# A change to a kernel

A Trainium2 kernel in raw Bass for eight cores. Each change is traced through the code before it is run; then its result is given, and at the end why.

## The inputs

From the reference program:

~~~python
kernel_name = 'mk_prb_d2_jaxref_r4_139f95'
~~~

The reference program's inputs, by name, type and shape, before any split over the cores:

~~~text
L0_attn_x: float32 [4, 1024, 256]
L0_attn_W_qkv: float32 [256, 768]
L0_attn_b_qkv: float32 [768]
L0_attn_W_out: float32 [256, 256]
L0_attn_b_out: float32 [256]
L0_ffn_Wq: float32 [256, 256]
L0_ffn_routers: float32 [255, 256]
L0_ffn_leaf_keys: float32 [256, 256]
L0_ffn_leaf_values: float32 [256, 256]
L0_ffn_Wout_w: float32 [256, 256]
L0_ffn_Wout_b: float32 [256]
L1_attn_W_kqv: float32 [256, 768]
L1_attn_b_kqv: float32 [768]
L1_attn_W_o: float32 [256, 256]
L1_attn_b_o: float32 [256]
L1_ffn_router_w: float32 [256, 8]
L1_ffn_gate_w: float32 [8, 256, 256]
L1_ffn_up_w: float32 [8, 256, 256]
L1_ffn_down_w: float32 [8, 256, 256]
L1_ffn_shared_gate_w: float32 [256, 512]
L1_ffn_shared_up_w: float32 [256, 512]
L1_ffn_shared_down_w: float32 [512, 256]
~~~

## The kernel

This version passes the check below. Parts that the changes do not touch are left out, as marked.

~~~python
from contextlib import ExitStack
import concourse.bass as bass
from concourse import mybir
F32 = mybir.dt.float32
BF16 = mybir.dt.bfloat16
F32R = mybir.dt.float32r
ACT = mybir.ActivationFunctionType
ALU = mybir.AluOpType
AX = mybir.AxisListType
P = 128
B, T, D = 4, 1024, 256
CORES = 8
PER_SEQ = CORES // B
TB = T // P
OWN = TB // PER_SEQ
C = OWN * P
KD = D // P
H, DK = 16, 16
NODE, DEPTH = 255, 8
E, ES = 8, 2
EA = E + ES
# ... lines 22 to 26 left out
G4 = 4
NG = H // G4
RUNS = [(3, 0, 0), (2, 0, 1), (1, 0, 2)]
PART_AT = ((0, 1, 2), (2, 1, 0))
ROWS = sum(n for n, _, _ in RUNS) * DK
MAXR = 3
TG = 8
GT = P // TG
Q4 = 4
UT = P // Q4
CH = 2
# ... lines 38 to 44 stand in the diff
ROWS_1 = ADDED + 3 * DK
PAIRS = G4 // 2
KQ_UNITS = [(0, 0), (2, 0), (0, 1), (1, 0), (3, 0), (1, 1)]
A_UNITS = [(p, s, i, part) for p in range(PAIRS) for i in range(OWN) for part in range((2 * (i + 1) * P + C - 1) // C) for s in range(2)]
NU = len(A_UNITS)
NQ = 2 * EA
# ... lines 51 to 60 left out
        self.eng, self.sem, self.n = eng, sem, 0
    def did(self, instruction):
        instruction.then_inc(self.sem, 1)
        self.n += 1
        self.eng.wait_ge(self.sem, self.n)
def spread(main, other):
    merged, k = [], 0
    for i, item in enumerate(main):
        merged += [item] * (item is not None)
        upto = len(other) * (i + 1) // len(main)
        merged += other[k:upto]
        k = upto
    return merged
# ... lines 74 to 78 left out
    order = []
    def of(kind, j, quads=False):
# ... lines 81 to 114 left out
    order = []
# ... lines 116 to 127 left out
def keys_order():
    order = [e for u in range(len(KQ_UNITS)) for e in [("KQ", 0, u)] + [("KS", 0, u - 1)] * (u > 0)]
    order += [("V", 0, 0), ("KS", 0, len(KQ_UNITS) - 1)]
    return order + [("V", 0, j) for j in range(1, TB)]
def find_max(g):
    order, of_pair = [], NU // PAIRS
    for u in range(NU):
        p, k = divmod(u, of_pair)
        order.append(("A", g, u))
        if k == 3 and p > 0:
            order.append(("NT", g, p - 1))
        if k == of_pair - 1:
            order.append(("N", g, p))
    return order + [("NT", g, PAIRS - 1)]
LEAD = 8
OUTPUT = [[("O1", 0, 0), ("O2", 0, 0)], [], [("O3", 0, 0)], [("O4", 0, n) for n in range(OWN)]]
LOAD = (45, 45, 36, 36, 25, 25, 15, 15)
def attention_order():
# ... lines 146 to 152 stand in the diff
        cut = [len(found) * m // 4 for m in range(5)]
        main = [(e, *steps[k + 1]) for e in ("S0", "S1") if k + 1 < len(steps)] + [("PV", g, t)]
        to = order if g < NG - 1 else end
# ... lines 156 to 165 left out
def orders():
    first = range(CH)
    enter = lambda tiles: [(e, 0, j) for e in ("norm0", "turn0") for j in tiles]
    low = lambda tiles: [("low0", 0, j) for j in tiles]
# ... lines 170 to 178 left out
    rest = [e for i in range(OWN + 2, TB + 3) for event in slot(i)
            for e in [event] + [None] * (3 if i > TB and event[0] in ("ctx0", "clow0", "add0", "norm1", "turn1") else 0)]
    cut = rest.index(("low1", 0, OWN - 1)) + 7
# ... lines 182 to 189 stand in the diff
LAST_READ = {"turn0": "xlow_ready", "qk0": "qk_whole", "vg0": "tanh_done", "max0": "m0_maxed", "negT0": "nr0_ready",
# ... lines 191 to 197 left out
    bank, before, last = {}, {}, {}
    for part, ring in ((ALONE, BANKS_ALONE), (BESIDE, BANKS_BESIDE), (LAST, BANKS_LAST), (END, BANKS_END)):
        turn = 0
        for event in part:
# ... lines 202 to 209 left out
BANK, BANK_BEFORE = share_banks()
def build(nc, x, rows, w_qkv, b_qkv, w_out, b_out0, wq, routersT, leafT, woutT, wout_b, w_kqv, b_kqv, b_cols, w_o,
          b_o, router_w, w_gate, w_up, w_down, out):
    ctx = ExitStack()
    with ctx:
        def sb(name, shape, dt=F32):
            return ctx.enter_context(nc.sbuf_tensor(name, shape, dt))
        xs = sb("xs", [P, TB, D])
        w1_r = sb("w1_r", [P, 2, KD, 3 * D], F32R)
# ... lines 219 to 229 stand in the diff
        ident2 = sb("ident2", [P, 2, P], BF16)
        mask_q = sb("mask_q", [P, 2, P], BF16)
# ... lines 232 to 236 left out
        var = sb("var", [P, 2 * TB])
        rstd = sb("rstd", [P, 2 * TB])
# ... lines 239 to 245 stand in the diff
        ns = sb("ns", [P, G4, OWN, MAXR], BF16)
        rc = sb("rc", [P, NG, OWN, G4])
# ... lines 248 to 255 left out
        base = nc.sbuf_base
        arena = sb("arena", [P, AREA])
        free, pieces = [0], []
        def take(shape, dt=F32, rows=P):
            words = 1
            for n in shape:
                words *= n
            if dt == BF16:
                words //= 2
            pieces.append(nc.alloc_sbuf_tensor_at(f"piece{len(pieces)}", [rows, *shape], dt, offset=base + 4 * free[0]))
            free[0] += (words + 7) // 8 * 8
            assert free[0] <= AREA, free[0]
            return pieces[-1][(slice(None),) * (1 + len(shape))]
        w0_r = take([2, KD, 3 * D], F32R)
        rq_r, wout_r, lw_r = (take([2, KD, D], F32R) for _ in range(3))
        KS0, QS0 = [take([CH, Q4, H, UT], BF16)], [take([CH, Q4, H, UT], BF16)]
# ... lines 272 to 282 stand in the diff
        leaf = [take([D // 2, 2]) for _ in range(2)]
        xn = [take([D]) for _ in range(2)]
        experts_at = free[0]
        free[0] = 0
        partsK = take([KD, 2, T], F32R)
# ... lines 288 to 293 stand in the diff
        ww = [take([2, KD, 3 * FF], F32R) for _ in range(WW)]
        raw = [take([KD, 3 * FF]) for _ in range(2)]
# ... lines 296 to 303 left out
        free[0] = staging_at
        wout_s, wo_s = (take([KD, D]) for _ in range(2))
        wq_s, rT_s, lT_s, wwT_s = (take([KD, D]) for _ in range(4))
        w0_s = take([KD, 3 * D])
        free[0] = end_at - KD * 3 * D
        w1_s = take([KD, 3 * D])
        free[0] = experts_at + (WW - 1) * 2 * KD * 3 * FF
        braw = take([5 * D], rows=1)
        blow = take([4 * D], F32R, rows=1)
        free[0] = hidden_at
        KS0.append(take([CH, Q4, H, UT], BF16))
        QS0.append(take([CH, Q4, H, UT], BF16))
        assert free[0] <= end_at - KD * 3 * D
        free[0] = experts_at
        KS += [take([PAIRS, T], F32R) for _ in range(2)]
        QS += [take([PAIRS, C], F32R) for _ in range(2)]
        PT = [take([G4, C]) for _ in range(2)]
        ctxN = take([OWN, D])
        CA = take([C])
        cT = [take([2, C], F32R) for _ in range(KD)]
        YT = take([KD, C])
# ... lines 325 to 332 stand in the diff
        scr_own = nc.dram_tensor("scr_own", (2, TG, UT), BF16).ap()
# ... lines 334 to 336 left out
        rows_k0, rows_q0 = scr_own[0], scr_own[1]
# ... lines 338 to 354 stand in the diff
            "y_evac yT_done y_added stored").split()}
        stack_0, stack = [s[f"stacked{j}"] for j in range(TB)], [s[f"stack{g}"] for g in range(NG)]
        raw_loaded, cb_loaded = [s["raw0"], s["raw1"]], [s["cb0"], s["cb1"]]
        v0_stored, v0_loaded = [s["v0_stored0"], s["v0_stored1"]], [s["v0_loaded0"], s["v0_loaded1"]]
        c0_stored, c0_loaded = [s["c0_stored0"], s["c0_stored1"]], [s["c0_loaded0"], s["c0_loaded1"]]
        def bank_reads(event):
            return [(s[LAST_READ[kind]], g * PER_GROUP.get(kind, 0) + n + 1) for kind, g, n in BANK_BEFORE.get(event, ())]
# ... lines 362 to 368 stand in the diff
            j, b = divmod(u, Q4)
# ... lines 370 to 372 left out
        def scores(stack_, p, s_, at, n):
            return stack_[HALF * s_:HALF * s_ + ROWS_1, p, at:at + n]
# ... lines 375 to 381 stand in the diff
        @block.sync
        def _(sp):
            xv = x.rearrange("(n p) d -> p n d", p=P)
            wv = lambda w: w.rearrange("(k p) n -> p k n", p=P)
            row = lambda a: a.rearrange("(o n) -> o n", o=1)
            def load_expert(e):
                if e >= 2:
                    sp.wait_ge(s["elow_done"], e - 1)
                for o, w in enumerate((w_gate, w_up, w_down)):
                    sp.dma_start(raw[e % 2][:, :, o * FF:(o + 1) * FF], wv(w[e])).then_inc(raw_loaded[e % 2], 16)
            def load_runs(dst, keys, part, sem):
                at = 0
# ... lines 394 to 414 stand in the diff
                    ch, side = divmod(n, 2)
# ... lines 416 to 421 stand in the diff
                    sp.wait_ge(s["partsq_stored"], 16 * (ch + 1))
                    sp.wait_ge(s["partsk_stored"], 16 * (ch + 1))
                    if ch == 1:
                        sp.wait_ge(s["low_done"], 2)
                    elif ch > 1:
                        sp.wait_ge(s["e0_scored"], Q4 * (LAST_IN_PLACE[n] + 1))
# ... lines 428 to 449 stand in the diff
                        sp.dma_start(dst, wv(src)).then_inc(s["w_loaded"], 16)
                elif kind == "wload":
                    load_expert(n)
                elif kind == "routeT":
                    sp.wait_ge(s["cmbT_ready"], 1)
                    sp.dma_start(scr_cmb, cT8).then_inc(s["cmb_stored"], 16)
                elif kind == "KS" and n % 3 == 2:
                    m = n // 3
# ... lines 458 to 463 stand in the diff
            sp.wait_ge(s["stored"], OWN * 16)
        @block.gpsimd
        def _(pool):
            G = nc.gpsimd
            step = Steps(pool, s["p_step"])
# ... lines 469 to 473 left out
            def power(at, n, count):
                pool.wait_ge(s["var_ready"], count)
                G.tensor_tensor(rstd[:, at:at + n], var[:, at:at + n], half[:, 0:n], ALU.pow).then_inc(s["rstd_ready"], 1)
# ... lines 477 to 488 stand in the diff
            for side in range(2):
                for tile, compare, fill, sign in ((mask_q, ALU.is_ge, NEG, 1), (mask_k, ALU.is_ge, NEG, -1), (ident2, ALU.not_equal, 1.0, 1)):
                    to = tile[HALF * side:HALF * (side + 1), :, :]
                    step.did(G.affine_select(out=to, in_=to, compare_op=compare, fill=fill, base=0,
# ... lines 493 to 503 stand in the diff
                pool.wait_ge(s["gate_ready"], j + 1)
                G.tensor_tensor(tree[0][:, 0:1], one[:, :], g[:, 0:1], ALU.subtract)
                step.did(G.tensor_tensor(tree[0][:, 1:2], one[:, :], g[:, 0:1], ALU.mult))
                for l in range(1, DEPTH):
# ... lines 508 to 515 left out
                    else:
# ... lines 517 to 525 stand in the diff
                    pool.wait_ge(s["ehigh_done"], n + 1)
                    G.tensor_tensor(ww[n % WW][:, 1, :, :], raw[n % 2], ww[n % WW][:, 0, :, :].bitcast(F32),
                                    ALU.subtract).then_inc(s["elow_done"], 1)
                elif kind == "M":
# ... lines 530 to 533 left out
                    else:
# ... lines 535 to 537 left out
                        G.tensor_tensor(h, h, cb[r % 2], ALU.mult).then_inc(s["hf_ready"], 1)
                elif kind == "X":
                    pool.wait_ge(s["hhigh_ready"], n + 1)
# ... lines 541 to 564 stand in the diff
            step = Steps(dve, s["d_step"])
            def low(to, whole, high):
                return V.tensor_tensor(to, whole, high.bitcast(F32), ALU.subtract)
            def variances(tile0, at, n):
                for j in range(n):
                    i = V.bn_stats(st[:, at + j, :], xs[:, tile0 + j, :])
                step.did(i)
                for j in range(n):
                    i = V.bn_aggr(mv[:, at + j, :], st[:, at + j, :])
                step.did(i)
# ... lines 575 to 584 stand in the diff
                step.did(V.tensor_scalar(to[0], nm_, -1.0, None, ALU.mult))
                step.did(V.scalar_tensor_tensor(rest, nm_, -1.0, to[0], ALU.mult, ALU.subtract))
                step.did(V.tensor_copy(to[1], rest))
                return V.tensor_tensor(to[2], rest, to[1], ALU.subtract)
# ... lines 589 to 605 left out
            for kind, g, n in ORDER:
                event = (kind, g, n)
                if kind == "stats0":
# ... lines 609 to 615 stand in the diff
                elif kind == "low0":
# ... lines 617 to 619 left out
                elif kind == "split0":
# ... lines 621 to 623 left out
                    whole = XF0[side].rearrange("p j c k t -> p (j c) (k t)")
                    step.did(V.tensor_tensor(whole, whole, to[0], ALU.subtract))
                    step.did(V.tensor_copy(to[1], whole))
                    V.tensor_tensor(to[2], whole, to[1], ALU.subtract).then_inc(s["split_ready"], 1)
# ... lines 628 to 645 stand in the diff
                    j, b = divmod(n, Q4)
                    dve.wait_ge(s["m0_scored"], n + 1)
                    V.tensor_reduce(nm0[:, :].rearrange("p (c b) -> p c b", b=Q4)[:, :, b], in_quads(PS[:, BANK[event], :]),
                                    AX.X, ALU.max).then_inc(s["m0_maxed"], 1)
                elif kind == "neg0":
# ... lines 651 to 662 stand in the diff
                        last = low(token_order(clT[n % 2][:, 1, k, :]), by_quarter(k), token_order(clT[n % 2][:, 0, k, :]))
# ... lines 664 to 668 left out
                elif kind == "add0":
                    dve.wait_ge(s["out_done"], n + 1)
                    V.tensor_tensor(xs[:, n, :], PS[:, BANK["out0", 0, n], 0:D], xs[:, n, :], ALU.add).then_inc(s["x2_done"], 1)
                elif kind == "stats1":
# ... lines 673 to 679 stand in the diff
                elif kind == "low1":
# ... lines 681 to 742 left out
        def _(act):
# ... lines 744 to 749 left out
            for kind, g, n in ORDER:
# ... lines 751 to 754 left out
                elif kind == "qk0":
                    ch, side = divmod(n, 2)
# ... lines 757 to 767 left out
                    act.wait_ge(s["qk_whole"], n + 1)
# ... lines 769 to 777 stand in the diff
                    A.copy(lw_r[:, 0, :, :], PS[:, 2:4, 0:D]).then_inc(s["high_done"], 1)
                elif kind == "weights0" and n == 3:
                    act.wait_ge(s["w_loaded"], 4 * 16)
# ... lines 781 to 783 left out
                elif kind == "vg0":
# ... lines 785 to 792 left out
                    A.activation(gates[:, 0:NODE], gates[:, 0:NODE], ACT.Copy, scale=0.5, bias=0.5).then_inc(s["gate_ready"], 1)
                elif kind == "negT0":
# ... lines 795 to 801 stand in the diff
                        act.wait_ge(s["c0_done"], j)
                    act.wait_ge(s["e0_scored"], n + 1)
                    A.activation(PT0[b], in_quads(PS[:, BANK[event], :]), ACT.Exp, scale=SCALE).then_inc(s["e0_ready"], 1)
# ... lines 805 to 815 stand in the diff
                        act.wait_ge(s["out_done"], n - 1)
# ... lines 817 to 859 left out
                        spread_weights(r + 2)
# ... lines 861 to 866 stand in the diff
                    if n == 0:
                        act.wait_ge(s["x2_done"], TB)
# ... lines 869 to 901 left out
        def _(pe):
# ... lines 903 to 914 left out
            for kind, g, n in ORDER:
# ... lines 916 to 940 left out
                elif kind == "vg0":
# ... lines 942 to 948 left out
                    three(PS[:, BANK[event], D:2 * D], lambda a, k: tile[:, a, k, :], lambda z, k: rq_r[:, z, k, :],
# ... lines 950 to 956 stand in the diff
                    last.then_inc(s["m0_scored"], 1)
                elif kind == "negT0":
# ... lines 959 to 965 stand in the diff
                    if b == 0:
                        pe.wait_ge(s["nr0_ready"], j + 1)
                    if n == 0:
                        pe.wait_ge(s["pick_ready"], 1)
# ... lines 970 to 976 stand in the diff
                    pe.wait_ge(v0_loaded[n % 2], 16 * (n // 2 + 1))
# ... lines 978 to 1045 left out
                          lambda z, k: w1_r[:, z, k, 2 * D:3 * D], False).then_inc(s["v_done"], 1)
                elif kind == "A":
# ... lines 1048 to 1054 stand in the diff
                    last = M.matmul(PS[:, BANK[event], 0:w], scores(QS[g], p, side, i * P, P), scores(KS[g], p, side, part * C, w),
                                    start=True, stop=not masked)
                    for which in range(2 * masked):
                        last = masked_tile(PS[:, BANK[event], own:own + P], side, mask_q, which)
                    last.then_inc(s["a_scored"], 1)
                elif kind == "NT":
                    pe.wait_ge(s["ns_ready"], g * PAIRS + n + 1)
# ... lines 1062 to 1066 left out
                elif kind in ("S0", "S1"):
                    p, q0 = int(kind[1]), n // 2 * P
                    if n == 0:
                        pe.wait_ge(s["nr_ready"], g * PAIRS + p + 1)
                        if g == 0 and p == 0:
                            pe.wait_ge(s["hs_ready"], NQ)
                            pe.wait_ge(s["y_evac"], 1)
                    if 2 * (g * TB + n) + p >= 2:
                        pe.wait_ge(s["p_ready"], 2 * (g * TB + n) + p - 1)
                    own = n % 2 == 0
                    for side in range(2):
                        last = M.matmul(PS[:, 2 * p + side, 0:C - q0], scores(KS[g], p, side, n * P, P), scores(QS[g], p, side, q0, C - q0),
                                        start=True, stop=not own)
                    for which in range(2 * own):
                        for side in range(2):
                            last = masked_tile(PS[:, 2 * p + side, 0:P], side, mask_k, which)
                    last.then_inc(s["s_scored"], 1)
                elif kind == "PV":
                    q0 = n // 2 * P
# ... lines 1086 to 1159 left out
    whole = np.empty((B, OWN, PER_SEQ, P, D), np.float32)
# ... lines 1161 to 1164 left out
~~~

## The check

Each version is built for the chip and then run in the instruction-level simulator with its race detector on. The run must end, and the outputs must be finite and agree with the reference within bounds. A version can fail by a data race, a semaphore race, a deadlock, NaN or inf, wrong values, a read of memory that it has not written, or a refusal by the build. The simulator fills memory that was never written with NaN and refuses most reads of bytes that still belong to an earlier tile.

## Change 1, to the kernel above

~~~diff
--- before.py
+++ after.py
@@ -38,7 +38,7 @@
 NCH = TB // CH
 CT_ = CH * P
 ROWS_0 = ROWS + TG
-MX0, MX = 64, GT * MAXR
+MX = GT * MAXR
 HALF = P // 2
 ADDED = MAXR + OWN
 RUNS_Q, RUNS_K = ((0, 2), (2, 1)), ((0, 1), (1, 2))
@@ -146,7 +146,7 @@
     steps = [(g, t) for g in range(NG) for t in range(TB)]
     maxima = [e for g in range(1, NG) for e in find_max(g)]
     per_group, at = len(maxima) // (NG - 1), LEAD
-    order, end = [("S0", 0, 0), ("S1", 0, 0)] + [("YT", 0, j) for j in range(OWN)], []
+    order, end = [("round", 0, 2), ("round", 0, 3), ("S0", 0, 0), ("S1", 0, 0)] + [("YT", 0, j) for j in range(OWN)], []
     for k, (g, t) in enumerate(steps):
         upto = min(len(maxima), LEAD + per_group * g + per_group * sum(LOAD[:t + 1]) // sum(LOAD))
         found, at = maxima[at:upto], max(at, upto)
@@ -182,8 +182,9 @@
     alone += rest[:cut] + [("logits", 0, 0)]
     beside = rest[cut:]
     experts, end = expert_order(), 5
-    lead = find_max(1)[:LEAD]
-    beside = spread(beside + keys_order() + find_max(0), experts[:-end]) + spread(lead, experts[-end:])
+    lead, first_max = find_max(1)[:LEAD], find_max(0)
+    first_max.insert(len(first_max) // 2, ("round", 0, 1))
+    beside = spread(beside + keys_order() + [("round", 0, 0)] + first_max, experts[:-end]) + spread(lead, experts[-end:])
     return alone, beside, *attention_order()
 ALONE, BESIDE, LAST, END = orders()
 ORDER = ALONE + BESIDE + LAST + END
@@ -219,11 +220,10 @@
         wo_r = sb("wo_r", [P, 2, KD, D], F32R)
         rw_r = sb("rw_r", [P, 2, KD, E], F32R)
         rw_s = sb("rw_s", [P, KD, E])
-        pick_at = nc.sbuf_base
-        pick = sb("pick", [P, GT, P], BF16)[MX0:MX0 + MX, :, :]
-        bias_r = nc.alloc_sbuf_tensor_at("bias_r", [2, 4 * D], F32R, offset=pick_at)
+        pick = sb("pick", [P, GT], BF16)
+        bias_r = sb("bias_r", [P, 4 * D], F32R)
         BV0, BOUT, BV, BO = 0, D, 2 * D, 3 * D
-        ones_r = sb("ones_r", [2, P], F32R)
+        ones_r = sb("ones_r", [P, P], F32R)
         bcols = sb("bcols", [P, 4 * KD])
         ident = sb("ident", [P, P])
         identb = sb("identb", [P, P], BF16)
@@ -239,7 +239,7 @@
         xb = sb("xb", [P, 2, 2, KD, C], F32R)
         nm0 = sb("nm0", [P, GT])
         nr0 = sb("nr0", [P, GT])
-        ns0 = sb("ns0", [P, GT, MAXR], BF16)
+        ns0 = sb("ns0", [P, P], BF16)
         nmp = sb("nmp", [P, G4, OWN, 2])
         nm = sb("nm", [P, G4, OWN])
         nmr = sb("nmr", [P, G4, OWN])
@@ -272,11 +272,11 @@
         XF0 = [take([CH, Q4, KD, UT]) for _ in range(2)]
         parts0 = [take([CH, Q4, 3, KD, UT], BF16) for _ in range(2)]
         V0 = [take([GT, 32]) for _ in range(2)]
-        nrT = [take([P], BF16)[MX0:MX0 + MX, :] for _ in range(2)]
+        nrT = [take([P], BF16) for _ in range(2)]
         Vt = [take([H, DK]) for _ in range(2)]
         PT0 = [take([Q4, P]) for _ in range(Q4)]
         CA0 = take([H, P // Q4])
-        cS = take([Q4, 2, KD, P // Q4])
+        cS = take([Q4, KD + 1, P // Q4])
         clT = [take([2, 4, P], F32R) for _ in range(2)]
         gates = take([D])
         tree = [take([2 ** l]) for l in range(1, DEPTH)]
@@ -288,6 +288,7 @@
         partsQ = take([KD, 2, C], F32R)
         KS = [take([PAIRS, T], F32R) for _ in range(2)]
         QS = [take([PAIRS, C], F32R) for _ in range(2)]
+        stage_k, stage_q = take([PAIRS, T]), take([PAIRS, C])
         vaug = take([TB, H, 32])
         assert free[0] <= experts_at
         free[0] = experts_at
@@ -325,8 +326,8 @@
         assert free[0] <= end_at
         PS = ctx.enter_context(nc.psum_tensor("PS", [P, 8, C], F32))
         scr_qk0 = nc.dram_tensor("scr_qk0", (NCH, 2, CH, Q4, 3, DK, H // KD, KD, UT), BF16).ap()
-        scr_v0 = nc.dram_tensor("scr_v0", (TB, H, TG, GT, DK), F32).ap()
-        scr_c0 = nc.dram_tensor("scr_c0", (TB, Q4, 2 * KD, DK // KD, H, P // Q4), F32).ap()
+        scr_v0 = nc.dram_tensor("scr_v0", (2, H, TG, GT, 2 * DK), F32).ap()
+        scr_c0 = nc.dram_tensor("scr_c0", (TB, Q4, KD + 1, DK // KD, H, P // Q4), F32).ap()
         scr_k = nc.dram_tensor("scr_k", (KD, 2, DK, H // KD, T), F32).ap()
         scr_q = nc.dram_tensor("scr_q", (KD, 2, DK, H // KD, C), F32).ap()
         scr_cmb = nc.dram_tensor("scr_cmb", (E, C), F32).ap()
@@ -338,17 +339,18 @@
         rows_k1 = flat_rows[2 * K0:2 * K0 + K1].rearrange("(r t) -> r t", t=T)
         rows_q1 = flat_rows[2 * K0 + K1:2 * K0 + K1 + (MAXR + OWN) * C].rearrange("(r t) -> r t", t=C)
         s = {name: ctx.enter_context(nc.semaphore(name)) for name in (
-            "folds_loaded bcols_loaded x_loaded others_loaded w0_loaded w_loaded own_stored const_done pick_ready fold_done high_done low_done "
+            "folds_loaded bcols_loaded x0_loaded x1_loaded others_loaded w0_loaded wv_loaded w_loaded own_stored "
+            "own_loaded rows_copied1 rows_copied2 const_done zeros_ready pick_ready fold_done high_done low_done "
             "rest_done brow_loaded bsum_ready blow_ready bias_ready consts_ready ones_ready raw0 raw1 ehigh_done elow_done "
             "d_step p_step "
             "var_ready rstd_ready xn_ready xT_done xhigh_ready xlow_ready qk_done qk_whole qk_evac split_ready "
             "partsq_stored partsk_stored stacked0 stacked1 stacked2 stacked3 stacked4 stacked5 stacked6 stacked7 proj_done v0_ready tanh_done gate_ready "
-            "v0_stored0 v0_stored1 v0_loaded0 v0_loaded1 leaf_ready m0_scored m0_maxed n0_ready n0T_done nr0_ready "
+            "ones_stored0 ones_stored1 v0_stored0 v0_stored1 v0_loaded0 v0_loaded1 leaf_ready m0_scored m0_maxed n0_ready n0T_done nr0_ready "
             "e0_scored e0_ready c0_done c0_evac c0_stored0 c0_stored1 c0_loaded0 c0_loaded1 "
             "cx_ready cxhigh_ready cxlow_ready lT_done lhigh_ready llow_ready out_done x2_done "
             "aug_ready ln_ready lnT_done bhigh_ready blow_ready1 kq_done kq_evac parts_ready "
             "parts_stored0 parts_stored1 v_done v_evac lg_done lg_evac lshifted lprobs_ready cmb_ready cmbT_done cmbT_ready "
-            "cmb_stored stack0 stack1 stack2 stack3 a_scored a_maxed ns_ready nsT_done nr_ready "
+            "cmb_stored stage_cleared rounded0 rounded1 rounded2 rounded3 stack0 stack1 stack2 stack3 a_scored a_maxed ns_ready nsT_done nr_ready "
             "s_scored p_ready pv_done c_evac ctxT_done cn_done woT_done wohigh_ready wolow_ready "
             "wo_done wo_added "
             "cb0 cb1 gu_done th_ready gated hs_ready hf_ready hhigh_ready hlow_ready y_done "
@@ -362,7 +364,7 @@
         def buffer0(j):
             return 1 if j // CH == 1 else 0
         LAST_IN_PLACE = {j: max((b for b in range(j) if (buffer0(b), b % CH) == (buffer0(j), j % CH)), default=None) for j in range(TB)}
-        STACK_DMAS = [2 * len(RUNS) + 2 * (LAST_IN_PLACE[j] is None) for j in range(TB)]
+        STACK_DMAS = 2 * len(RUNS)
         def tokens(j, n=P):
             return slice(j % OWN * P, j % OWN * P + n)
         def quad_columns(stack_, rows_, u, c):
@@ -375,7 +377,7 @@
         in_tiles = lambda a: a.rearrange("p (s t) -> p s t", t=P)
         in_blocks = lambda a: a.rearrange("p (k t) -> p k t", k=KD)
         token_order = lambda a: a.rearrange("p (t c b) -> p c t b", c=Q4, b=Q4)
-        by_quarter = lambda k: cS[:, :, 0, k, :].rearrange("p c (t b) -> p c t b", b=Q4)
+        by_quarter = lambda k: cS[:, :, k, :].rearrange("p c (t b) -> p c t b", b=Q4)
         output = lambda j, k: PS[:, OUT_BANK + j // 2, j % 2 * D:(j % 2 + 1) * D] if k == 0 else PS[:, j, 0:D]
         in_quads = lambda a: a.rearrange("p (c t) -> p c t", c=Q4)
         block = ctx.enter_context(nc.Block())
@@ -394,21 +396,25 @@
                 for n, q_part, k_part in RUNS:
                     sp.dma_start(dst[at * DK:(at + n) * DK, :, :], part(k_part if keys else q_part, n)).then_inc(sem, 16)
                     at += n
-            def load_rows(j):
-                for dst, src in ((QS0[buffer0(j)], rows_q0), (KS0[buffer0(j)], rows_k0)):
-                    to = dst[ROWS:ROWS_0, j % CH, :, :, :].rearrange("p c h t -> p (c h) t")
-                    sp.dma_start(to, src.unsqueeze(1).to_broadcast([TG, Q4 * H, UT])).then_inc(stack_0[j], 16)
-            sp.dma_start(xs[:, 0:OWN, :], xv[:, 0:OWN, :]).then_inc(s["x_loaded"], 16)
-            sp.dma_start(w0_s, wv(w_qkv)).then_inc(s["w0_loaded"], 16)
+            def copy_rows(j, sem):
+                for stack_ in (QS0, KS0):
+                    place, first = (stack_[b][ROWS:ROWS_0, k, :, :, :].rearrange("p c h t -> p (c h t)")
+                                    for b, k in ((buffer0(j), j % CH), (0, 0)))
+                    sp.dma_start(place, first).then_inc(sem, 16)
+            sp.dma_start(xs[:, 0:CH, :], xv[:, 0:CH, :]).then_inc(s["x0_loaded"], 16)
+            sp.dma_start(w0_s[:, :, 0:2 * D], wv(w_qkv)[:, :, 0:2 * D]).then_inc(s["w0_loaded"], 16)
             sp.dma_start(bcols[:, :], b_cols).then_inc(s["bcols_loaded"], 16)
+            sp.dma_start(w0_s[:, :, 2 * D:3 * D], wv(w_qkv)[:, :, 2 * D:3 * D]).then_inc(s["wv_loaded"], 16)
+            sp.dma_start(xs[:, CH:OWN, :], xv[:, CH:OWN, :]).then_inc(s["x1_loaded"], 16)
+            for dst, src in ((wq_s, wq), (rT_s, routersT), (lT_s, leafT), (wwT_s, woutT)):
+                sp.dma_start(dst, wv(src)).then_inc(s["folds_loaded"], 16)
             for o, src in ((BV0, row(b_qkv)[:, 2 * D:3 * D]), (BOUT, row(b_out0)), (4 * D, row(wout_b)),
                            (BV, row(b_kqv)[:, 2 * D:3 * D]), (BO, row(b_o))):
                 sp.dma_start(braw[:, o:o + D], src).then_inc(s["brow_loaded"], 16)
-            for dst, src in ((wq_s, wq), (rT_s, routersT), (lT_s, leafT), (wwT_s, woutT)):
-                sp.dma_start(dst, wv(src)).then_inc(s["folds_loaded"], 16)
             sp.wait_ge(s["own_stored"], 2 * 16)
-            for j in range(CH):
-                load_rows(j)
+            for stack_, src in ((QS0, rows_q0), (KS0, rows_k0)):
+                to = stack_[0][ROWS:ROWS_0, 0, :, :, :].rearrange("p c h t -> p (c h) t")
+                sp.dma_start(to, src.unsqueeze(1).to_broadcast([TG, Q4 * H, UT])).then_inc(s["own_loaded"], 16)
             sp.dma_start(xs[:, OWN:TB, :], xv[:, OWN:TB, :]).then_inc(s["others_loaded"], 16)
             for kind, g, n in ORDER:
                 if kind == "split0":
@@ -416,6 +422,11 @@
                     sp.wait_ge(s["split_ready"], n + 1)
                     sp.dma_start(scr_qk0[ch, side].rearrange("j c a d h b t -> (d h) (j c a) (b t)"),
                                  parts0[side].rearrange("p j c a b t -> p (j c a) (b t)")).then_inc(s[("partsq_stored", "partsk_stored")[side]], 16)
+                    if n == 1:
+                        sp.wait_ge(s["ones_ready"], 2)
+                        for m in range(2):
+                            sp.dma_start(scr_v0[m].rearrange("g t c d -> (g t) (c d)"),
+                                         V0[m].rearrange("p c d -> p (c d)")).then_inc(s[f"ones_stored{m}"], 16)
                 elif kind == "stack0":
                     ch, j = divmod(n, CH)
                     buf = buffer0(n)
@@ -428,22 +439,30 @@
                     for dst, side in ((KS0[buf], 1), (QS0[buf], 0)):
                         part = lambda p, k: scr_qk0[ch, side, j, :, p:p + k].rearrange("c a d h b t -> (a d) c (h b t)")
                         load_runs(dst[:, j, :, :, :].rearrange("p c h t -> p c (h t)"), side == 1, part, stack_0[n])
-                    if ch > 0 and LAST_IN_PLACE[n] is None:
-                        load_rows(n)
+                    if n == 0:
+                        sp.wait_ge(s["own_loaded"], 2 * 16)
+                        copy_rows(1, s["rows_copied1"])
+                    elif n == 1:
+                        sp.wait_ge(s["low_done"], 2)
+                        for to in range(CH, 2 * CH):
+                            copy_rows(to, s["rows_copied2"])
                 elif kind == "vg0":
                     sp.wait_ge(s["v0_ready"], n + 1)
-                    sp.dma_start(scr_v0[n].rearrange("g t c d -> (t c) g d"), Vt[n % 2]).then_inc(v0_stored[n % 2], 16)
+                    if n < 2:
+                        sp.wait_ge(s[f"ones_stored{n}"], 16)
+                    else:
+                        sp.wait_ge(v0_loaded[n % 2], 16 * (n // 2))
+                    sp.dma_start(scr_v0[n % 2, :, :, :, 0:DK].rearrange("g t c d -> (t c) g d"), Vt[n % 2]).then_inc(v0_stored[n % 2], 16)
                 elif kind == "vload0":
-                    sp.wait_ge(s["ones_ready"], 2)
                     sp.wait_ge(v0_stored[n % 2], 16 * (n // 2 + 1))
                     if n >= 2:
                         sp.wait_ge(s["c0_done"], n - 1)
-                    sp.dma_start(V0[n % 2][:, :, 0:DK], scr_v0[n].rearrange("g t c d -> (g t) c d")).then_inc(v0_loaded[n % 2], 16)
+                    sp.dma_start(V0[n % 2].rearrange("p c d -> p (c d)"), scr_v0[n % 2].rearrange("g t c d -> (g t) (c d)")).then_inc(v0_loaded[n % 2], 16)
                 elif kind == "cload0":
-                    sp.wait_ge(c0_stored[n % 2], 16 * (n // 2 + 1))
+                    sp.wait_ge(c0_stored[n % 2], Q4 * 16 * (n // 2 + 1))
                     if n >= 1:
                         sp.wait_ge(s["cxlow_ready"], n)
-                    sp.dma_start(cS.rearrange("p c s b t -> p (c s b) t"),
+                    sp.dma_start(cS.rearrange("p c q t -> p (c q) t"),
                                  scr_c0[n].rearrange("c q d h t -> (d h) (c q) t")).then_inc(c0_loaded[n % 2], 16)
                 elif kind == "wload0":
                     for dst, src in ((wout_s, w_out), (w1_s, w_kqv), (wo_s, w_o), (rw_s[:, :, :], router_w)):
@@ -458,6 +477,23 @@
                     sp.wait_ge(s["parts_ready"], n + 1)
                     for scr, parts in ((scr_k, partsK), (scr_q, partsQ)):
                         sp.dma_start(scr[m].rearrange("a d h t -> (d h) a t"), parts[:, m, :, :].bitcast(F32)).then_inc(s[f"parts_stored{m}"], 16)
+                elif kind == "KS" and n in (3, 4) or kind == "YE":
+                    for g_ in {3: (0,), 4: (1,), 0: (2, 3)}[n]:
+                        sp.wait_ge(s[f"parts_stored{g_ // 2}"], 2 * 16)
+                        if g_ >= 1:
+                            sp.wait_ge(s[f"rounded{g_ - 1}"], 2)
+                        else:
+                            sp.wait_ge(s["stage_cleared"], 2)
+                        for side in range(2):
+                            h0 = g_ % 2 * G4 + side
+                            for dst, scr, runs in ((stage_k, scr_k, RUNS_K), (stage_q, scr_q, RUNS_Q)):
+                                for at, n_parts in runs:
+                                    to = HALF * side + ADDED + at * DK
+                                    sp.dma_start(dst[to:to + n_parts * DK, :, :],
+                                                 scr[g_ // 2, 0:n_parts, :, h0:h0 + G4 - 1:2, :].rearrange("a d p t -> (a d) p t")).then_inc(stack[g_], 16)
+                            for dst, src, w in ((stage_k, rows_k1, T), (stage_q, rows_q1, C)):
+                                sp.dma_start(dst[HALF * side:HALF * side + ADDED, :, :],
+                                             src.unsqueeze(1).to_broadcast([ADDED, PAIRS, w])).then_inc(stack[g_], 16)
                 elif kind == "O4" and n >= OWN:
                     sp.wait_ge(s["wo_added"], n + 1)
                     sp.dma_start(out.rearrange("(n p) d -> p n d", p=P)[:, n - OWN, :], xs[:, n - OWN, :]).then_inc(s["stored"], 16)
@@ -477,12 +513,14 @@
             step.did(G.memset(ident[:, :], 0.0))
             step.did(G.affine_select(out=ident[:, :], in_=ident[:, :], compare_op=ALU.not_equal, fill=1.0,
                                      base=0, pattern=[[-1, P]], channel_multiplier=1))
-            G.tensor_scalar(ones_r[:, :], ident[0:2, :], 0.0, 1.0, ALU.mult, ALU.add).then_inc(s["consts_ready"], 1)
-            power(0, OWN, 1)
+            G.tensor_scalar(ones_r[:, :], ident[:, :], 0.0, 1.0, ALU.mult, ALU.add).then_inc(s["consts_ready"], 1)
+            G.memset(bias_r[:, :].bitcast(F32), 0.0).then_inc(s["zeros_ready"], 1)
+            power(0, CH, 1)
             pool.wait_ge(s["blow_ready"], 1)
             G.dma_start(bias_r[1:2, :], blow.bitcast(F32)).then_inc(s["bias_ready"], 16)
             for i in range(2):
-                G.memset(V0[i][:, :, DK:32], 1.0).then_inc(s["ones_ready"], 1)
+                G.memset(V0[i], 1.0).then_inc(s["ones_ready"], 1)
+            power(CH, CH, 2)
             step.did(G.memset(mask_q[:, :, :], 0.0))
             step.did(G.memset(mask_k[:, :, :], 0.0))
             step.did(G.memset(ident2[:, :, :], 0.0))
@@ -493,11 +531,11 @@
                                              pattern=[[sign * HALF, 2], [-sign, P]], channel_multiplier=sign))
             G.tensor_scalar(identb[:, :], ident[:, :], 1.0, None, ALU.mult).then_inc(s["const_done"], 1)
             pool.wait_ge(s["const_done"], 1)
-            step.did(G.memset(pick, 1.0))
-            step.did(G.affine_select(out=pick, in_=pick, compare_op=ALU.is_ge, fill=0.0,
-                                     base=0, pattern=[[-MAXR, GT], [0, P]], channel_multiplier=1))
-            G.affine_select(out=pick, in_=pick, compare_op=ALU.is_ge, fill=0.0,
-                            base=MAXR - 1, pattern=[[MAXR, GT], [0, P]], channel_multiplier=-1).then_inc(s["pick_ready"], 1)
+            step.did(G.memset(pick[:, :], 1.0))
+            step.did(G.affine_select(out=pick[:, :], in_=pick[:, :], compare_op=ALU.is_ge, fill=0.0,
+                                     base=0, pattern=[[-MAXR, GT]], channel_multiplier=1))
+            G.affine_select(out=pick[:, :], in_=pick[:, :], compare_op=ALU.is_ge, fill=0.0,
+                            base=MAXR - 1, pattern=[[MAXR, GT]], channel_multiplier=-1).then_inc(s["pick_ready"], 1)
             pool.wait_ge(s["pick_ready"], 1)
             def grow_tree(j):
                 g = gates
@@ -517,9 +555,9 @@
                         i.then_inc(s["leaf_ready"], 1)
             for kind, g, n in ORDER:
                 if kind == "stats0":
-                    power(OWN, OWN, 2)
+                    power(OWN, OWN, 3)
                 elif kind == "stats1":
-                    power(TB + n, 1, 3 + n)
+                    power(TB + n, 1, 4 + n)
                 elif kind == "tree0":
                     grow_tree(n)
                 elif kind == "WL" and n < WW:
@@ -541,24 +579,17 @@
                     pool.wait_ge(s["hf_ready"], n + 1)
                     G.tensor_tensor(HR[n % NHR][:, 1, :], HS[n % NHS], HR[n % NHR][:, 0, :].bitcast(F32),
                                     ALU.subtract).then_inc(s["hlow_ready"], 1)
-                elif kind == "V" and n in (1, 3) or kind == "YE":
-                    for g_ in {1: (0,), 3: (1,), 0: (2, 3)}[n]:
-                        pool.wait_ge(s[f"parts_stored{g_ // 2}"], 2 * 16)
-                        if g_ >= 2:
-                            pool.wait_ge(s["y_done"], NQ)
-                        for side in range(2):
-                            h0 = g_ % 2 * G4 + side
-                            for dst, scr, runs in ((KS[g_], scr_k, RUNS_K), (QS[g_], scr_q, RUNS_Q)):
-                                for at, n_parts in runs:
-                                    to = HALF * side + ADDED + at * DK
-                                    G.dma_start(dst[to:to + n_parts * DK, :, :],
-                                                 scr[g_ // 2, 0:n_parts, :, h0:h0 + G4 - 1:2, :].rearrange("a d p t -> (a d) p t")).then_inc(stack[g_], 16)
-                            for dst, src, w in ((KS[g_], rows_k1, T), (QS[g_], rows_q1, C)):
-                                G.dma_start(dst[HALF * side:HALF * side + ADDED, :, :],
-                                             src.unsqueeze(1).to_broadcast([ADDED, PAIRS, w])).then_inc(stack[g_], 16)
+                elif kind == "round" and n > 0:
+                    pool.wait_ge(stack[n], 16 * 12)
+                    if n >= 2:
+                        pool.wait_ge(s["y_done"], NQ)
+                    for to, from_ in ((KS[n], stage_k), (QS[n], stage_q)):
+                        G.tensor_scalar(to, from_, 1.0, None, ALU.mult).then_inc(s[f"rounded{n}"], 1)
                 elif kind == "KQ" and n == 0:
                     pool.wait_ge(s["x2_done"], TB)
                     G.memset(vaug[:, :, :, DK:32], 1.0).then_inc(s["aug_ready"], 1)
+                    for to in (stage_k, stage_q):
+                        G.memset(to, 0.0).then_inc(s["stage_cleared"], 1)
         @block.vector
         def _(dve):
             V = nc.vector
@@ -575,10 +606,9 @@
                 V.tensor_scalar(var[:, at:at + n], mv[:, at:at + n, 1], EPS, None, ALU.add).then_inc(s["var_ready"], 1)
             V.memset(nmp[:, :, :, :], LOWEST)
             V.memset(rep8[:, :, :], -1.0)
-            dve.wait_ge(s["x_loaded"], 16)
-            variances(0, 0, OWN)
-            dve.wait_ge(s["brow_loaded"], 5 * 16)
-            V.tensor_tensor(braw[:, BOUT:BOUT + D], braw[:, BOUT:BOUT + D], braw[:, 4 * D:5 * D], ALU.add).then_inc(s["bsum_ready"], 1)
+            V.memset(ns0[:, :], 0.0)
+            dve.wait_ge(s["x0_loaded"], 16)
+            variances(0, 0, CH)
             def normed(to, j, at):
                 return V.tensor_scalar(to, xs[:, j, :], mv[:, at:at + 1, 0], rstd[:, at:at + 1], ALU.subtract, ALU.mult)
             def negated_parts(nm_, rest, to):
@@ -609,7 +639,7 @@
                     dve.wait_ge(s["others_loaded"], 16)
                     variances(OWN, OWN, OWN)
                 elif kind == "norm0":
-                    dve.wait_ge(s["rstd_ready"], 1 + n // OWN)
+                    dve.wait_ge(s["rstd_ready"], 1 + min(n // CH, 2))
                     if n >= 2:
                         dve.wait_ge(s["xT_done"], n - 1)
                     normed(xn[n % 2], n, n).then_inc(s["xn_ready"], 1)
@@ -628,18 +658,23 @@
                 elif kind == "weights0" and n == 0:
                     dve.wait_ge(s["high_done"], 1)
                     low(w0_r[:, 1, :, 0:2 * D], w0_s[:, :, 0:2 * D], w0_r[:, 0, :, 0:2 * D]).then_inc(s["low_done"], 1)
+                    dve.wait_ge(s["x1_loaded"], 16)
+                    variances(CH, CH, CH)
                 elif kind == "weights0" and n == 1:
+                    dve.wait_ge(s["brow_loaded"], 5 * 16)
+                    V.tensor_tensor(braw[:, BOUT:BOUT + D], braw[:, BOUT:BOUT + D], braw[:, 4 * D:5 * D], ALU.add).then_inc(s["bsum_ready"], 1)
                     dve.wait_ge(s["high_done"], 2)
+                    low(w0_r[:, 1, :, 2 * D:3 * D], w0_s[:, :, 2 * D:3 * D], w0_r[:, 0, :, 2 * D:3 * D])
+                    dve.wait_ge(s["high_done"], 3)
                     low(blow, braw[:, 0:4 * D], bias_r[0:1, :]).then_inc(s["blow_ready"], 1)
-                    low(w0_r[:, 1, :, 2 * D:3 * D], w0_s[:, :, 2 * D:3 * D], w0_r[:, 0, :, 2 * D:3 * D])
                 elif kind == "weights0" and n == 2:
-                    dve.wait_ge(s["high_done"], 3)
+                    dve.wait_ge(s["high_done"], 4)
                     low(rq_r[:, 1, :, :], PS[:, 0:2, 0:D], rq_r[:, 0, :, :])
                     low(lw_r[:, 1, :, :], PS[:, 2:4, 0:D], lw_r[:, 0, :, :]).then_inc(s["low_done"], 1)
                 elif kind == "weights0":
                     for m, (r, w) in enumerate(((wout_r, wout_s), (w1_r[:, :, :, :], w1_s), (wo_r[:, :, :, :], wo_s),
                                                 (rw_r[:, :, :, :], rw_s[:, :, :]))):
-                        dve.wait_ge(s["high_done"], m + 4)
+                        dve.wait_ge(s["high_done"], m + 5)
                         last = low(r[:, 1, :, :], w, r[:, 0, :, :])
                     last.then_inc(s["rest_done"], 1)
                 elif kind == "max0":
@@ -651,12 +686,13 @@
                     dve.wait_ge(s["m0_maxed"], Q4 * (n + 1))
                     if n >= 1:
                         dve.wait_ge(s["n0T_done"], n)
-                    negated_parts(nm0[:, :], nr0[:, :], [ns0[:, :, p] for p in range(MAXR)]).then_inc(s["n0_ready"], 1)
+                    negated_parts(nm0[:, :], nr0[:, :], [ns0[:, 0:MX].rearrange("p (g r) -> p g r", r=MAXR)[:, :, p] for p in range(MAXR)]).then_inc(s["n0_ready"], 1)
                 elif kind == "ctx0":
                     c_ = cS
                     dve.wait_ge(c0_loaded[n % 2], 16 * (n // 2 + 1))
-                    step.did(V.reciprocal(c_[:, :, 1, :, :], c_[:, :, 1, :, :]))
-                    V.tensor_tensor(c_[:, :, 0, :, :], c_[:, :, 0, :, :], c_[:, :, 1, :, :], ALU.mult).then_inc(s["cx_ready"], 1)
+                    step.did(V.reciprocal(c_[:, :, KD, :], c_[:, :, KD, :]))
+                    V.tensor_tensor(c_[:, :, 0:KD, :], c_[:, :, 0:KD, :], c_[:, :, KD, :].unsqueeze(2).to_broadcast([P, Q4, KD, P // Q4]),
+                                    ALU.mult).then_inc(s["cx_ready"], 1)
                 elif kind == "clow0":
                     dve.wait_ge(s["cxhigh_ready"], n + 1)
                     for k in range(KD):
@@ -673,7 +709,7 @@
                     dve.wait_ge(s["x2_done"], n + 1)
                     variances(n, TB + n, 1)
                 elif kind == "norm1":
-                    dve.wait_ge(s["rstd_ready"], 3 + n)
+                    dve.wait_ge(s["rstd_ready"], 4 + n)
                     if n >= 2:
                         dve.wait_ge(s["lnT_done"], n - 1)
                     normed(xn2[n % 2], n, TB + n).then_inc(s["ln_ready"], 1)
@@ -769,9 +805,11 @@
                     A.copy(parts0[side][:, :, :, PART_AT[side][0], :, :].rearrange("p j c k t -> p (j c) (k t)"),
                            XF0[side].rearrange("p j c k t -> p (j c) (k t)")).then_inc(s["qk_evac"], 1)
                 elif kind == "weights0" and n == 1:
+                    act.wait_ge(s["wv_loaded"], 16)
+                    A.copy(w0_r[:, 0, :, 2 * D:3 * D], w0_s[:, :, 2 * D:3 * D]).then_inc(s["high_done"], 1)
                     act.wait_ge(s["bsum_ready"], 1)
-                    A.copy(bias_r[0:1, :], braw[:, 0:4 * D])
-                    A.copy(w0_r[:, 0, :, 2 * D:3 * D], w0_s[:, :, 2 * D:3 * D]).then_inc(s["high_done"], 1)
+                    act.wait_ge(s["zeros_ready"], 1)
+                    A.copy(bias_r[0:1, :], braw[:, 0:4 * D]).then_inc(s["high_done"], 1)
                 elif kind == "weights0" and n == 2:
                     act.wait_ge(s["fold_done"], 1)
                     A.copy(rq_r[:, 0, :, :], PS[:, 0:2, 0:D])
@@ -795,7 +833,7 @@
                     act.wait_ge(s["n0T_done"], n + 1)
                     if n >= 2:
                         act.wait_ge(s["e0_scored"], Q4 * (n - 1))
-                    A.copy(nrT[n % 2], PS[MX0:MX0 + MX, BANK[event], 0:P]).then_inc(s["nr0_ready"], 1)
+                    A.copy(nrT[n % 2], PS[:, BANK[event], 0:P]).then_inc(s["nr0_ready"], 1)
                 elif kind == "exp0":
                     j, b = divmod(n, Q4)
                     if j >= 1:
@@ -805,11 +843,13 @@
                 elif kind == "pv0":
                     act.wait_ge(s["c0_done"], n + 1)
                     if n >= 1:
-                        act.wait_ge(c0_stored[(n - 1) % 2], 16 * ((n - 1) // 2 + 1))
+                        act.wait_ge(c0_stored[(n - 1) % 2], Q4 * 16 * ((n - 1) // 2 + 1))
                     A.copy(CA0.rearrange("p h (t b) -> p b h t", b=Q4),
                            PS[:, BANK[event], :].rearrange("p (b h t) -> p b h t", b=Q4, h=H)).then_inc(s["c0_evac"], 1)
                     act.wait_ge(s["c0_evac"], n + 1)
-                    act.dma_start(scr_c0[n].rearrange("c q d h t -> (c q d) (h t)"), CA0.rearrange("p h t -> p (h t)")).then_inc(c0_stored[n % 2], 16)
+                    for c in range(Q4):
+                        act.dma_start(scr_c0[n, c].rearrange("q d h t -> (q d) (h t)"),
+                                      CA0[32 * c:32 * c + (KD + 1) * DK // KD, :, :].rearrange("p h t -> p (h t)")).then_inc(c0_stored[n % 2], 16)
                 elif kind == "ctx0":
                     act.wait_ge(s["cx_ready"], n + 1)
                     if n >= 2:
@@ -861,6 +901,10 @@
                 elif kind == "YE":
                     act.wait_ge(s["y_done"], NQ)
                     A.copy(YT, PS[:, ACC:ACC + KD, :]).then_inc(s["y_evac"], 1)
+                elif kind == "round" and n == 0:
+                    act.wait_ge(stack[0], 16 * 12)
+                    for to, from_ in ((KS[0], stage_k), (QS[0], stage_q)):
+                        A.copy(to, from_).then_inc(s["rounded0"], 1)
                 elif kind == "KQ":
                     blk, half_ = KQ_UNITS[n]
                     act.wait_ge(s["kq_done"], n + 1)
@@ -950,7 +994,14 @@
                           True).then_inc(s["proj_done"], 1)
                 elif kind == "max0":
                     if n % Q4 == 0:
-                        pe.wait_ge(stack_0[n // Q4], 16 * STACK_DMAS[n // Q4])
+                        pe.wait_ge(stack_0[n // Q4], 16 * STACK_DMAS)
+                        rows_of = n // Q4
+                        if rows_of == 0:
+                            pe.wait_ge(s["own_loaded"], 2 * 16)
+                        elif rows_of == 1:
+                            pe.wait_ge(s["rows_copied1"], 2 * 16)
+                        elif rows_of == CH:
+                            pe.wait_ge(s["rows_copied2"], 4 * 16)
                     for c in range(Q4):
                         last = M.matmul(PS[:, BANK[event], c * P:(c + 1) * P], quad_columns(QS0, ROWS_0, n, c),
                                         quad_columns(KS0, ROWS_0, n, c), start=True, stop=True)
@@ -959,7 +1010,7 @@
                     if n == 0:
                         pe.wait_ge(s["const_done"], 1)
                     pe.wait_ge(s["n0_ready"], n + 1)
-                    M.matmul(PS[MX0:MX0 + MX, BANK[event], 0:P], ns0[:, :, :].rearrange("p g r -> p (g r)"), identb[:, :],
+                    M.matmul(PS[:, BANK[event], 0:P], ns0[:, :], identb[:, :],
                              start=True, stop=True).then_inc(s["n0T_done"], 1)
                 elif kind == "exp0":
                     j, b = divmod(n, Q4)
@@ -970,7 +1021,7 @@
                     for c in range(Q4):
                         to = PS[:, BANK[event], c * P:(c + 1) * P]
                         M.matmul(to, quad_columns(KS0, ROWS_0, n, c), quad_columns(QS0, ROWS_0, n, c), start=True, stop=False)
-                        last = M.matmul(to, pick[:, Q4 * c + b, :], nrT[j % 2], start=False, stop=True)
+                        last = M.matmul(to, pick[:, Q4 * c + b:Q4 * c + b + 1].to_broadcast([P, P]), nrT[j % 2], start=False, stop=True)
                     last.then_inc(s["e0_scored"], 1)
                 elif kind == "pv0":
                     pe.wait_ge(s["e0_ready"], Q4 * (n + 1))
@@ -1048,7 +1099,7 @@
                     p, side, i, part = A_UNITS[n]
                     w = a_width(i, part)
                     if n == 0:
-                        pe.wait_ge(stack[g], 16 * 12)
+                        pe.wait_ge(s[f"rounded{g}"], 2)
                         pe.wait_ge(s["const_done"], 1)
                     own = 2 * i * P - part * C
                     masked = 0 <= own < w
~~~

### Trace

1. Hunks, in order.
- `MX0` goes; `MX = GT*MAXR` = 48.
- New `("round",0,0..3)` events in BESIDE and LAST.
- `pick` becomes [P,GT]; `bias_r` and `ones_r` get 128 partitions; `ns0` becomes [P,P].
- `nrT` is unsliced, `cS` is [Q4,KD+1,32], and `stage_k`/`stage_q` are new.
- `scr_v0` has two slots of 32 columns; `scr_c0` has 3 q-rows.
- Semaphores split or added: `x0_loaded`, `x1_loaded`, `wv_loaded`, `own_loaded`, `rows_copied*`, `zeros_ready`, `ones_stored*`, `stage_cleared`, `rounded*`.
- SP: split loads, `copy_rows`, ones stores, and group stacks moved here from Pool.
- Pool: zeroing, ones, second `power`, rounds 1 to 3. ACT: round 0. DVE: variances in three parts, new `high_done` numbers. PE: new waits.

2. Variance counts. `var_ready` becomes 1 (tiles 0,1), 2 (`weights0` 0, tiles 2,3), 3 (`stats0`), then 4+n. Pool's `power` waits for 1, 2, 3, 4+n. `norm0` waits `1 + min(n // CH, 2)`: tile 1 gives 1, tile 3 gives 2, tile 7 gives 3. `norm1` waits 4+n. The numbers agree. `power(CH, CH, 2)` stands behind `blow_ready`, which DVE raises in `weights0` 1. Could DVE stop at `norm0` 2 before `weights0` 1? The lines that place those events are left out, so the printed code shows no cycle.

3. `high_done`. ACT `weights0` 1 now increments twice (V weights 2, bias 3), n=2 gives 4, and n=3 gives 5 to 8. DVE waits 2, 3, 4, m+5. DVE raises `bsum_ready` before waiting for `high_done`; ACT copies V weights without it and then waits. There is no cycle. DVE's sum into `braw` and its later read are separated by ACT's completed wait on `bsum_ready` and by `high_done` 3.

4. `bias_r`: Pool zeroes all rows, ACT waits `zeros_ready` before row 0, and the row-1 DMA waits `blow_ready`, which follows ACT. All writers are ordered. Rows 2 to 127 are zero, so `ones_r` of all ones adds nothing extra. The memset goes through `.bitcast(F32)` into memory that a float32r matmul may read. Would the build object to an unrounded producer? The Trainium skill does not say; zero is numerically exact. The PE bias lines are left out. This remains a small risk.

5. `pick`, `ns0`, `nrT`. `ns0` columns 48 to 127 are zeroed by DVE at the start, and columns 0 to 47 get parts at 3g+r. The transpose writes 128 partitions, and ACT copies all of them to `nrT`. `pick[p,g]` is 1 for 3g <= p <= 3g+2; g=0 gives 0..2 and g=15 gives 45..47, so rows 48 and up are zero. The stationary operand has column step 0; the Trainium skill's TensorE page gives steps from -1,023 to 1,024 for the fast weight load, so it is not excluded. Contraction runs over 128 written rows.

6. V path. V0 is memset to 1.0, `ones_ready` 2 is waited for at `split0` 1, and both slots are stored. `vg0` 0 and 1 wait `ones_stored`; n=2 waits `v0_loaded0` >= 16, and n=7 waits `v0_loaded1` >= 48, the loads of 1, 3, 5. The load writes V0 only after `v0_stored`, hence after the ones DMA has read it, and after `c0_done` n-1. Addresses: (t c) merges because t steps 16*32; 128 rows. Would `vg0` n come before `vload0` n-2 on SP? That order is left out.

7. Context path. `(KD+1)*DK//KD` = 24 rows per quarter, starting at 0, 32, 64, 96. Row 16 onward is the ones sum, so q=2 is the divisor. Each tile adds four DMAs, 64; SP waits `Q4*16*(n//2+1)` for tile n, and ACT waits `Q4*16*((n-1)//2+1)` for tile n-1. CA0 is rewritten only after tile n-1's 64. The load's (c q) merges because c steps 3*8*512; (d h) is 128. The reciprocal is stepped before the broadcast multiply. `by_quarter` and the new `cS` agree.

8. First stacks. `buffer0` is 1 only for tiles 2 and 3. Tile 0's eight rows arrive by broadcast (`own_loaded` 32). `copy_rows(1)` follows that wait. Tiles 2 and 3 are copied after `low_done` 2, the wait that guards the overlaid buffer in the old path. PE waits `rows_copied1` 32 at tile 1 and `rows_copied2` 64 at tile 2. Later tiles reuse rows 96..103, which `load_runs` (rows 0..95) never touches. `STACK_DMAS` is 6, matching three runs on two sides.

9. Space before `experts_at`, in words. Second layout: partsK 4096, partsQ 2048, KS 4096, QS 2048, stages 2048+1024, vaug 4096 = 19456. First layout: w0_r 3072, three folds 3072, KS0/QS0 4096, XF0 1024, parts0 1536, V0 1024, nrT 128, Vt 512, PT0 2048, CA0 512, cS 384, clT 2048, gates 256, tree 264, leaf 512, xn 512 = 21000. The assertion holds by 1544 words. The moved `vaug` and the stages cover parts0, V0, PT0, CA0, cS and clT; Pool writes them after `x2_done` 8, which follows the last output matmul.

10. Group staging. Pool clears both stages, `stage_cleared` 2. SP at KS 3 waits that and `parts_stored0` 32 (stored at KS 2), then issues 2*(4+2) = 12 DMAs on `stack0`. ACT round 0 waits 192 and raises `rounded0` to 2. At KS 4 SP waits `rounded0` before refilling; Pool round 1 follows; YE does groups 2 and 3 with `rounded1` and `rounded2`. Each refill therefore follows the readers. Rows 55..63 hold zeros from the clear, so the full-height copies read written bytes. PE waits `rounded{g}` 2. Plain F32 now goes over SP, and the engine makes the float32r result, so SP has no cast in the printed scratch copies; the dtype of `rows` is not printed.

11. Does SP's stop at KS 4 deadlock? ACT reaches round 0 after V 7; SP meanwhile holds back KS 5 and any `wload` in between. KS 5's store is needed only from group 2. A `wload` placed in the window whose weights ACT or PE needs before round 0 would close a cycle. About ten main events lie in the window, late in a long spread; `expert_order` is left out, and raw is double-buffered, so loads run ahead of use. No cycle is shown.

12. Rounds 2 and 3. SP's group 3 waits `rounded2`, from Pool after `stack2` and `y_done` 20; Pool does round 2 before 3. KS[2] and KS[3] overlay expert memory only after that wait. No cycle appears.

13. Weighing: counts, shapes, space and refills close. The riskiest new access is the refill of the shared stage, closed by `sp.wait_ge(s[f"rounded{g_ - 1}"], 2)`. What remains is deadlock through unprinted event order (step 11, then steps 2 and 6), and after that the F32 zeroing of `bias_r`. The forecast is a pass.

Verdict before the run: it passes the check (chance of passing: 72 in 100).

### Result

The version passed the check. It also gave the right result on a Trainium2 chip.

## Why change 1 passed

A near version read memory that it had not written, or went out of bounds:

~~~text
RuntimeError: Attempt to read data for sbuf tensor piece44_93 (id: 87) accessed memory that's potentially conflicting with
  - piece42_91 (line 264, 
~~~

From that version to this one (the hunks that bear on the fault; 3 others are left out):

~~~diff
--- before.py
+++ after.py
@@ -266,10 +267,4 @@
             assert free[0] <= AREA, free[0]
             return pieces[-1][(slice(None),) * (1 + len(shape))]
-        def twice(shape):
-            at, both = free[0], []
-            for dt in (F32, F32R):
-                free[0] = at
-                both.append([take(shape, dt) for _ in range(2)])
-            return both
         w0_r = take([2, KD, 3 * D], F32R)
         rq_r, wout_r, lw_r = (take([2, KD, D], F32R) for _ in range(3))
@@ -292,6 +287,7 @@
         partsK = take([KD, 2, T], F32R)
         partsQ = take([KD, 2, C], F32R)
-        KS, KSr = twice([PAIRS, T])
-        QS, QSr = twice([PAIRS, C])
+        KS = [take([PAIRS, T], F32R) for _ in range(2)]
+        QS = [take([PAIRS, C], F32R) for _ in range(2)]
+        stage_k, stage_q = take([PAIRS, T]), take([PAIRS, C])
         vaug = take([TB, H, 32])
         assert free[0] <= experts_at
@@ -321,8 +317,6 @@
         assert free[0] <= end_at - KD * 3 * D
         free[0] = experts_at
-        for whole, view, shape in ((KS, KSr, [PAIRS, T]), (QS, QSr, [PAIRS, C])):
-            more, more_r = twice(shape)
-            whole += more
-            view += more_r
+        KS += [take([PAIRS, T], F32R) for _ in range(2)]
+        QS += [take([PAIRS, C], F32R) for _ in range(2)]
         PT = [take([G4, C]) for _ in range(2)]
         ctxN = take([OWN, D])
@@ -487,14 +481,16 @@
                     for g_ in {3: (0,), 4: (1,), 0: (2, 3)}[n]:
                         sp.wait_ge(s[f"parts_stored{g_ // 2}"], 2 * 16)
-                        if g_ >= 2:
-                            sp.wait_ge(s["y_done"], NQ)
+                        if g_ >= 1:
+                            sp.wait_ge(s[f"rounded{g_ - 1}"], 2)
+                        else:
+                            sp.wait_ge(s["stage_cleared"], 2)
                         for side in range(2):
                             h0 = g_ % 2 * G4 + side
-                            for dst, scr, runs in ((KS[g_], scr_k, RUNS_K), (QS[g_], scr_q, RUNS_Q)):
+                            for dst, scr, runs in ((stage_k, scr_k, RUNS_K), (stage_q, scr_q, RUNS_Q)):
                                 for at, n_parts in runs:
                                     to = HALF * side + ADDED + at * DK
                                     sp.dma_start(dst[to:to + n_parts * DK, :, :],
                                                  scr[g_ // 2, 0:n_parts, :, h0:h0 + G4 - 1:2, :].rearrange("a d p t -> (a d) p t")).then_inc(stack[g_], 16)
-                            for dst, src, w in ((KS[g_], rows_k1, T), (QS[g_], rows_q1, C)):
+                            for dst, src, w in ((stage_k, rows_k1, T), (stage_q, rows_q1, C)):
                                 sp.dma_start(dst[HALF * side:HALF * side + ADDED, :, :],
                                              src.unsqueeze(1).to_broadcast([ADDED, PAIRS, w])).then_inc(stack[g_], 16)
@@ -584,7 +580,15 @@
                     G.tensor_tensor(HR[n % NHR][:, 1, :], HS[n % NHS], HR[n % NHR][:, 0, :].bitcast(F32),
                                     ALU.subtract).then_inc(s["hlow_ready"], 1)
+                elif kind == "round" and n > 0:
+                    pool.wait_ge(stack[n], 16 * 12)
+                    if n >= 2:
+                        pool.wait_ge(s["y_done"], NQ)
+                    for to, from_ in ((KS[n], stage_k), (QS[n], stage_q)):
+                        G.tensor_scalar(to, from_, 1.0, None, ALU.mult).then_inc(s[f"rounded{n}"], 1)
                 elif kind == "KQ" and n == 0:
                     pool.wait_ge(s["x2_done"], TB)
                     G.memset(vaug[:, :, :, DK:32], 1.0).then_inc(s["aug_ready"], 1)
+                    for to in (stage_k, stage_q):
+                        G.memset(to, 0.0).then_inc(s["stage_cleared"], 1)
         @block.vector
         def _(dve):
@@ -898,4 +902,8 @@
                     act.wait_ge(s["y_done"], NQ)
                     A.copy(YT, PS[:, ACC:ACC + KD, :]).then_inc(s["y_evac"], 1)
+                elif kind == "round" and n == 0:
+                    act.wait_ge(stack[0], 16 * 12)
+                    for to, from_ in ((KS[0], stage_k), (QS[0], stage_q)):
+                        A.copy(to, from_).then_inc(s["rounded0"], 1)
                 elif kind == "KQ":
                     blk, half_ = KQ_UNITS[n]
@@ -1092,9 +1100,9 @@
                     w = a_width(i, part)
                     if n == 0:
-                        pe.wait_ge(stack[g], 16 * 12)
+                        pe.wait_ge(s[f"rounded{g}"], 2)
                         pe.wait_ge(s["const_done"], 1)
                     own = 2 * i * P - part * C
                     masked = 0 <= own < w
-                    last = M.matmul(PS[:, BANK[event], 0:w], scores(QSr[g], p, side, i * P, P), scores(KSr[g], p, side, part * C, w),
+                    last = M.matmul(PS[:, BANK[event], 0:w], scores(QS[g], p, side, i * P, P), scores(KS[g], p, side, part * C, w),
                                     start=True, stop=not masked)
                     for which in range(2 * masked):
@@ -1119,5 +1127,5 @@
                     own = n % 2 == 0
                     for side in range(2):
-                        last = M.matmul(PS[:, 2 * p + side, 0:C - q0], scores(KSr[g], p, side, n * P, P), scores(QSr[g], p, side, q0, C - q0),
+                        last = M.matmul(PS[:, 2 * p + side, 0:C - q0], scores(KS[g], p, side, n * P, P), scores(QS[g], p, side, q0, C - q0),
                                         start=True, stop=not own)
                     for which in range(2 * own):
~~~

The change moves the group stacks from Pool's DMA to SP. The Trainium skill says a float32r destination fed from float32 always casts, and only GpSimd-issued DMAs cast. So SP needs an F32 destination while the score matmuls read F32R.

The bytes stay right because SP fills `stage_k`/`stage_q`, and `A.copy(to, from_)` or `G.tensor_scalar(to, from_, 1.0, None, ALU.mult)` writes `KS[g]`/`QS[g]` under the names that `scores(QS[g], ...)` and `scores(KS[g], ...)` read. PE waits `rounded{g}` at 2. `stage_cleared` covers rows 55..63 and 119..127, which no DMA fills.

The near version made two handles per address with `twice`: SP wrote F32 `KS`/`QS`, and PE read F32R `KSr`/`QSr`. By the stated check, the simulator refuses most reads of bytes that still belong to an earlier tile. Counting the `take` calls, piece42 is likely `QS[0]` and piece44 `QSr[0]`, the first score matmul's stationary operand.

The rule comes from the check and the message. It is simulator bookkeeping: the two handles name the same bytes, but how a chip would take unrounded bytes there is not run.

The trace in hindsight. The forecast was right. Step 10 decided it: SP moves F32, an engine writes the F32R tile, and PE waits `rounded{g}`. It did not ask whether two names share those bytes, the failure of the near version.

Step 9's list of covered tiles leaves out `nrT` and `Vt`, which the stages also cover. The counts recompute: 21000 and 19456 words, 12 DMAs (192), 64 per `scr_c0` tile, `high_done` 1 to 8.

Steps 2, 6 and 11 rested on left-out event order. Passing settles those deadlock doubts, and step 4's doubt about `memset` through `.bitcast(F32)`: the build took it and the chip result was right.

To carry over. When a DMA that cast into a float32r tile moves to the SP queue, check that an engine instruction writes the tile under the same name the matmul reads, and that the matmul waits on that instruction; the simulator refuses a matmul's read through an F32R piece of bytes that were last written through a separate F32 piece taken at the same address.
